# A change to a kernel

A Trainium2 kernel in raw Bass. Each change is traced through the code before it is run; then its result is given, and at the end why.

## The kernel

This version passes the check below. Lines that stand in the diff are not repeated here, as marked.

~~~python
import concourse.bass as bass
from concourse import mybir
from contextlib import ExitStack
TABLES = 26
F = TABLES + 1
D = 128
BATCH = 2048
N1, N2 = 512, 256
S, J = 4, 64
BLOCK = S * J
BLOCKS = BATCH // BLOCK
HALVES = BLOCK // 128
GM = S * F
GW = F - 1
# ... lines 15 to 25 stand in the diff
    for g, n in GROUPS:
        out.append(at)
        at += n * (g + n - 1)
    return out, at
GROUP_AT, ZUSED = group_columns()
ZC = 3
ZW = ZC * 128
A_UNITS = [[("onehot", n) for n in range(NO // 2)],
           [("rows", p) for p in range(6)] + [("bottom", 0)] + [("rows", p) for p in range(6, NR)]]
NA = [len(units) for units in A_UNITS]
C_UNITS = [("columns", q) for q in range(9)] + [("chunk", c) for c in range(ZC)] + \
          [("layer1", 0), ("layer1", 1), ("layer2", 0), ("layer3", 0)]
NC = len(C_UNITS) // 2
NHI = ZC + 4
GSETS = 8
STEPS = [("onehot", 0), ("C", 0), ("C", 1), ("rows", 0), ("C", 2), ("C", 3), ("onehot", (1, 0, 4)), ("C", 4), ("C", 5),
         ("onehot", (1, 4, 8)), ("C", 6), ("C", 7), ("rows", 1), ("C", 8), ("onehot", 2), ("C", 9), ("rows", 2), ("C", 10),
         ("onehot", 3), ("C", 11), ("rows", 3), ("C", 12), ("rows", 4), ("C", 13), ("rows", 5), ("onehot", 4),
         ("bottom", 0), ("onehot", (5, 0, 2)), ("rows", 6), ("C", 14), ("rows", 7), ("onehot", (5, 2, 5)), ("rows", 8),
         ("onehot", (5, 5, 8)), ("rows", 9), ("C", 15)] + [("B", k) for k in range(GSETS)]
FIRST_STEPS = [("onehot", 0), ("rows", 0), ("onehot", 1), ("rows", 1), ("onehot", 2), ("rows", 2), ("onehot", 3),
               ("rows", 3), ("onehot", 4), ("rows", 4), ("onehot", 5), ("rows", 5), ("bottom", 0)] + \
# ... lines 48 to 56 stand in the diff
    ACT = mybir.ActivationFunctionType
    ctx = ExitStack()
    with ctx:
        def sb(name, shape, dt=fp32):
            return ctx.enter_context(nc.sbuf_tensor(name, shape, dt))
        def pb(name, shape):
            return ctx.enter_context(nc.psum_tensor(name, shape, fp32))
        def sem(name):
            return ctx.enter_context(nc.semaphore(name))
# ... lines 66 to 74 stand in the diff
        ident = sb("ident", [128, 128])
        XT = sb("XT", [128, J, S, F])
        bottom_hi = sb("bottom_hi", [128, BLOCK], fp32r)
        bottom_lo = sb("bottom_lo", [128, BLOCK], fp32r)
        gram = sb("gram", [GM, J, GW])
# ... lines 80 to 90 stand in the diff
        w2_lo = sb("w2_lo", [128, N1 // 128, N2], fp32r)
# ... lines 92 to 97 stand in the diff
        idx_ready = [sem(f"idx_ready{i}") for i in range(2)]
# ... lines 99 to 106 stand in the diff
        raw_split = sem("raw_split")
        consts_ready = sem("consts_ready")
        vocab_ready = sem("vocab_ready")
        weights_ready = sem("weights_ready")
        pads_set = sem("pads_set")
        a_full = [sem(f"a_full{i}") for i in range(2)]
        a_done = [sem(f"a_done{i}") for i in range(2)]
        g_full = sem("g_full")
        g_part = [sem(f"g_part_{e}") for e in ("vector", "scalar")]
        g_done = [sem(f"g_done{e}") for e in ("vector", "scalar")]
        c_full = [sem(f"c_full{i}") for i in range(2)]
# ... lines 118 to 124 stand in the diff
                return XT_by_feature[:, 0:1, :, :], psA[1][:, 0:BLOCK].rearrange("p (f s j) -> p f s j", s=S, j=J)
            a, b = ROWS[n] if kind == "rows" else ONEHOT[2 * n:2 * n + 2]
            src = psA[kind == "rows"][:, 0:2 * BLOCK].rearrange("p (f s j) -> p f s j", s=S, j=J)
            return XT_by_feature[:, a + 1:b + 2:b - a, :, :], src
        def a_count(bank, unit, m):
            return m * NA[bank] + (A_UNITS[bank].index(unit) + 1)
        def as_register(engine, count):
            return count if isinstance(count, int) else engine.to_reg(count)
# ... lines 133 to 145 stand in the diff
            def load_idx(m, at, parity):
                sp.dma_start(idx[parity][:, :, :], ids[bass.ds(at, BLOCK), :].rearrange(
                    "(h p) f -> p h f", p=128)).then_inc(idx_ready[parity], 16)
            def load_bottom(at):
                sp.dma_start(bottom_rows[:, :, :], bottom[bass.ds(at, BLOCK), :].rearrange(
                    "(h p) d -> p h d", p=128)).then_inc(bottom_ready, 16)
            def load_ids(i, at):
                sp.dma_start(ids_bc[:, i, :], ids_by_table[BY_ONEHOT[i]:BY_ONEHOT[i] + 1, bass.ds(at, BLOCK)]
                             .partition_broadcast(128)).then_inc(ids_ready[i], 16)
# ... lines 155 to 162 stand in the diff
                    src = w1_pieces[n - NO - 3] if n > NO + 2 else w2.rearrange("(t p) n -> p t n", p=128)
                    sp.dma_start(raw[:, n % RAW, :].rearrange("p (t n) -> p t n", t=src.shape[1]),
                                 src).then_inc(raw_ready[n % RAW], 32)
            load_idx(0, 0, 0)
            load_piece(0)
            sp.dma_start(vocab_sb[0:VP, :], vocab).then_inc(vocab_ready, 16)
            load_ids(0, 0)
            load_ids(1, 0)
            load_piece(1)
            sp.dma_start(ident[:, :], identity).then_inc(consts_ready, 16)
            load_piece(2)
            for i in range(2, NO + 2):
                load_ids(i, 0)
            load_idx(1, BLOCK, 1)
# ... lines 177 to 209 stand in the diff
                pool.wait_ge(idx_ready[parity], (visit + 1) * 16)
                for p, pair in enumerate(ROWS):
                    if p == EXTRA and not reuse:
                        continue
                    if reuse:
                        count = as_register(pool, a_count(1, ("rows", p), m - 1))
# ... lines 216 to 221 stand in the diff
                                bass.IndirectOffsetOnAxis(ap=idx[parity][:, h, t:t + 1], axis=0),
                            ).then_inc(rows_ready[p], 16)
            gather_block(0, 0, 0, reuse=False)
            gather_block(1, 1, 0)
            with pool.Fori(1, BLOCKS // 2) as i:
                gather_block(i * 2, 0, i)
# ... lines 228 to 233 stand in the diff
                        pe.wait_ge(a_done[0], a_count(0, ("onehot", t // 2), m) - 1)
# ... lines 235 to 246 stand in the diff
                pe.wait_ge(a_done[1], a_count(1, ("bottom", 0), m) - 1)
                if first:
                    pe.wait_ge(consts_ready, 16)
                pe.wait_ge(bottom_ready, (m + 1) * 16)
                for h in range(HALVES):
                    last = nc.tensor.transpose(psA[1][:, h * 128:(h + 1) * 128], bottom_rows[:, h, :], ident[:, :])
                last.then_inc(a_full[1], 1)
            def extra_tables(m):
                pe.wait_ge(a_done[1], a_count(1, ("rows", EXTRA), m) - 1)
# ... lines 256 to 277 stand in the diff
                    for i in range(2):
                        pe.wait_ge(a_done[i], (m + 1) * NA[i])
                if not first or k >= 2:
                    for e in range(2):
                        pe.wait_ge(g_done[e], m * GSETS + k - 1)
                for i in range(8):
                    last = nc.tensor.matmul(psG[k % 2][0:GM, i // 4, (i % 4) * S * GW:(i % 4 + 1) * S * GW],
                                            XT[:, 8 * k + i, :, :].rearrange("p s f -> p (s f)"), XT[:, 8 * k + i, :, 1:F],
                                            start=True, stop=True)
                last.then_inc(g_full, 1)
            def layer(out_rows, w_hi, w_lo, n, features, chunks, ends):
                columns = slice(n * 128, (n + 1) * 128)
                products = [p for t in chunks for hi, lo in [features[t]]
                            for p in ((w_hi[:, t, columns], hi), (w_hi[:, t, columns], lo), (w_lo[:, t, columns], hi))]
                for q, (w, x) in enumerate(products):
                    last = nc.tensor.matmul(out_rows, w, x, start=(ends[0] and q == 0),
                                            stop=(ends[1] and q == len(products) - 1))
                return last
            def phase_c(u, m, first):
                kind, n = C_UNITS[u]
                bank = psC[u % 2]
                bank_free = as_register(pe, m * NC + u // 2)
                if kind == "columns":
                    grams_there = as_register(pe, (m + 1) * GSETS)
                    pe.wait_ge(consts_ready, 16)
                    if n == 0:
                        for i in range(2):
                            pe.wait_ge(g_done[i], grams_there)
                elif kind == "chunk":
                    columns_there = [as_register(pe, m * NC + 5 - i) for i in range(2)]
                    pe.wait_ge(pads_set, 1)
                    if n == 0:
                        for i in range(2):
                            pe.wait_ge(c_done[i], columns_there[i])
                if not first or u >= 2:
                    pe.wait_ge(c_done[u % 2], bank_free)
                if kind == "columns":
                    g0, count = GROUPS[n]
                    for i in range(count):
                        last = nc.tensor.transpose(bank[0:J, i * GM:(i + 1) * GM], gram[:, :, g0 - 1 + i],
                                                   ident[0:GM, 0:GM])
                elif kind == "chunk":
                    for s in range(S):
                        last = nc.tensor.transpose(bank[:, s * J:(s + 1) * J], pairs[:, s, n * 128:(n + 1) * 128],
                                                   ident[0:J, 0:J])
                elif kind == "layer1":
# ... lines 324 to 330 stand in the diff
                    chunk_order = (ZC, 0, 1, 2)
                    for i in range(2):
                        for t in chunk_order:
                            if n == 0 and i == 0 and t < ZC:
                                unit = C_UNITS.index(("chunk", t))
                                pe.wait_ge(c_done[unit % 2], m * NC + (unit // 2 + 1))
                            last = layer(bank[:, i * BLOCK:(i + 1) * BLOCK], w1_hi, w1_lo, 2 * n + i, features,
                                         [t], (t == chunk_order[0], t == chunk_order[-1]))
                elif kind == "layer2":
                    features = [(h1_hi[:, t, :], h1_lo[:, t, :]) for t in range(N1 // 128)]
                    for i in range(2):
                        for t in range(N1 // 128):
                            if i == 0 and t % 2 == 0:
                                pe.wait_ge(h1_split, m * 2 + (t // 2 + 1))
                            elif i == 0:
                                pe.wait_ge(c_done[t // 2], m * NC + 7)
                            last = layer(bank[:, i * BLOCK:(i + 1) * BLOCK], w2_hi, w2_lo, i, features,
                                         [t], (t == 0, t == N1 // 128 - 1))
                else:
                    pe.wait_ge(c_done[0], m * NC + 8)
                    for t in range(N2 // 128):
# ... lines 352 to 358 stand in the diff
                    elif step == "onehot":
                        if isinstance(n, tuple):
                            onehot_table(n[0], m, first, range(n[1], n[2]))
# ... lines 362 to 378 stand in the diff
            rows_to = F * (s + 1)
            src = psG[k % 2][0:rows_to, b, 0:4 * S * GW].rearrange("p (j s g) -> p j s g", s=S, g=GW)[:, :, s, :]
            return gram[0:rows_to, 8 * k + 4 * b:8 * k + 4 * b + 4, :], src
        def parts(k, s, m):
            return (m * GSETS + k) * (S - 1) + (S - s)
        def pair_views(n):
            g0, count = GROUPS[n]
            width = g0 + count - 1
            src = psC[n % 2][0:J, 0:count * GM].rearrange("p (g s f) -> p g s f", s=S, f=F)[:, :, :, 0:width]
            dst = pairs[:, :, GROUP_AT[n]:GROUP_AT[n] + count * width].rearrange("p s (g f) -> p g s f", g=count)
            return dst, src
# ... lines 390 to 406 stand in the diff
                if VK - 1 in slices:
                    last.then_inc(onehot_made[t], 1)
            def split_piece(n):
                hi, lo, lanes = PIECES[n]
                dve.wait_ge(hi_made, n + 1)
                nc.vector.tensor_tensor(lo, raw[0:lanes, n % RAW, :], hi.bitcast(fp32),
                                        ALU.subtract).then_inc(raw_split, 1)
            def phase_a(n, m):
                dve.wait_ge(a_full[0], a_count(0, ("onehot", n), m))
                dst, src = xt_views("onehot", n)
                nc.vector.tensor_copy(dst, src).then_inc(a_done[0], 1)
            def bottom_output(m):
                dve.wait_ge(a_done[1], a_count(1, ("bottom", 0), m))
                nc.vector.tensor_tensor(bottom_lo[:, :].rearrange("p (s j) -> p s j", s=S),
                                        XT[:, :, :, 0].rearrange("p j s -> p s j"),
                                        bottom_hi[:, :].bitcast(fp32).rearrange("p (s j) -> p s j", s=S),
                                        ALU.subtract).then_inc(bottom_split, 1)
            def phase_b(k, m):
                dve.wait_ge(g_full, m * GSETS + k + 1)
                for s in reversed(range(S)):
                    dst, src = gram_views(k, 0, s)
                    if s < S - 1:
                        dve.wait_ge(g_part[0], parts(k, s + 1, m))
                    nc.vector.tensor_copy(dst, src).then_inc(g_part[0] if s else g_done[0], 1)
            def phase_c(u, m):
                kind, n = C_UNITS[u]
                if kind == "chunk":
                    dve.wait_ge(c_hi_made, m * NHI + n + 1)
                    nc.vector.tensor_tensor(pairs_lo[:, n, :], psC[u % 2][:, 0:BLOCK],
                                            pairs_hi[:, n, :].bitcast(fp32), ALU.subtract).then_inc(c_done[u % 2], 1)
                elif kind == "layer1":
                    for i in range(2):
                        dve.wait_ge(c_hi_made, m * NHI + (ZC + 2 * n + i + 1))
                        nc.vector.tensor_tensor(h1_lo[:, 2 * n + i, :], h1[:, i, :], h1_hi[:, 2 * n + i, :].bitcast(fp32),
                                                ALU.subtract).then_inc(c_done[u % 2] if i else h1_split, 1)
                elif u % 2 == 0:
                    dve.wait_ge(c_full[0], m * NC + u // 2 + 1)
                    if kind == "columns":
                        dst, src = pair_views(n)
                        last = nc.vector.tensor_copy(dst, src)
                    else:
                        for i in range(2):
                            last = nc.vector.tensor_scalar(h2[:, i, :], psC[0][:, i * BLOCK:(i + 1) * BLOCK],
                                                           b2_sb[:, i:i + 1], 0.0, ALU.add, ALU.max)
                    last.then_inc(c_done[0], 1)
            def first_block():
                dve.wait_ge(vocab_ready, 16)
                for t in range(NO + 2):
                    split_piece(t)
                    make_onehot(t, 0, first=True)
                    if t in (2, 4):
                        phase_a((t - 2) // 2, 0)
                    if t == NO:
                        bottom_output(0)
# ... lines 461 to 480 stand in the diff
                    elif step == "bottom":
                        bottom_output(m)
                    elif step == "B":
                        phase_b(n, m)
# ... lines 485 to 494 stand in the diff
        def _(act):
            def split_piece(n):
                hi, lo, lanes = PIECES[n]
                act.wait_ge(raw_ready[n % RAW], (n // RAW + 1) * 32)
                nc.scalar.copy(hi, raw[0:lanes, n % RAW, :]).then_inc(hi_made, 1)
            def phase_a(kind, n, m):
                act.wait_ge(a_full[1], a_count(1, (kind, n), m))
                if kind == "bottom":
                    nc.scalar.copy(bottom_hi[:, :], psA[1][:, 0:BLOCK])
                dst, src = xt_views(kind, n)
                nc.scalar.copy(dst, src).then_inc(a_done[1], 1)
            def phase_b(k, m):
                act.wait_ge(g_full, m * GSETS + k + 1)
                for s in reversed(range(S)):
                    dst, src = gram_views(k, 1, s)
# ... lines 510 to 516 stand in the diff
                    nc.scalar.copy(pairs_hi[:, n, :], psC[u % 2][:, 0:BLOCK]).then_inc(c_hi_made, 1)
                elif kind == "layer1":
                    act.wait_ge(c_full[u % 2], m * NC + u // 2 + 1)
                    if n == 1:
                        act.wait_ge(c_done[0], m * NC + 7)
                    for i in range(2):
                        for h in (h1[:, i, :], h1_hi[:, 2 * n + i, :]):
                            last = nc.scalar.activation(h, psC[u % 2][:, i * BLOCK:(i + 1) * BLOCK],
                                                        ACT.Relu, bias=b1_sb[:, 2 * n + i:2 * n + i + 1])
                        last.then_inc(c_hi_made, 1)
                elif u % 2 == 1:
                    act.wait_ge(c_full[1], m * NC + u // 2 + 1)
                    if kind == "columns":
# ... lines 530 to 560 stand in the diff
        width = g0 + count - 1
        for i in range(count):
            for f in range(g0 + i):
                rows[at + i * width + f] = f * F - f * (f + 1) // 2 + (g0 + i - f - 1)
    pairs = F * (F - 1) // 2
    return rows + list(range(pairs, pairs + D))
def kernel(**inputs):
    import numpy as np
    import concourse.bacc as bacc
    from concourse.bass_utils import run_bass_kernel_spmd as run
    nc = bacc.Bacc("TRN2", target_bir_lowering=False, num_devices=1)
    src = np.array(w1_rows())
    w1 = np.zeros((ZW + D, N1), inputs["W_top1"].dtype)
    w1[src >= 0] = np.asarray(inputs["W_top1"])[src[src >= 0]]
    arrays = {
        "bottom": inputs["r_bottom_output"],
        "ids": inputs["ids"],
        "ids_by_table": np.asarray(inputs["ids"]).T,
        **{f"tbl_{t}": inputs[f"tbl_{t}"] for t in range(TABLES)},
        "w1": w1,
        "b1": np.asarray(inputs["b_top1"]).reshape(N1 // 128, 128).T,
        "w2": inputs["W_top2"],
        "b2": np.asarray(inputs["b_top2"]).reshape(N2 // 128, 128).T,
        "w3": np.asarray(inputs["W_top3"]).reshape(N2 // 128, 128).T,
        "identity": np.eye(128, dtype=np.float32),
        "vocab": np.arange(VP * VK, dtype=np.float32).reshape(VP, VK),
    }
    arrays = {f"in_{k}": np.ascontiguousarray(a) for k, a in arrays.items()}
    aps = {k[3:]: nc.dram_tensor(k, a.shape, mybir.dt.from_np(a.dtype), kind="ExternalInput").ap()
           for k, a in arrays.items()}
    out = nc.dram_tensor("out_y", (BATCH, 1), mybir.dt.float32, kind="ExternalOutput").ap()
    dlrm_tower(nc, aps["bottom"], aps["ids"], aps["ids_by_table"], [aps[f"tbl_{t}"] for t in range(TABLES)],
               aps["w1"], aps["b1"], aps["w2"], aps["b2"], aps["w3"], aps["identity"], aps["vocab"], out)
    return run(nc, [arrays], core_ids=[0]).results[0]["out_y"]
~~~

## The check

Each version is built for the chip and then run in the instruction-level simulator with its race detector on. The run must end, and the outputs must be finite and agree with the reference within bounds. A version can fail by a data race, a semaphore race, a deadlock, NaN or inf, wrong values, a read of memory that it has not written, or a refusal by the build. The simulator fills memory that was never written with NaN and refuses most reads of bytes that still belong to an earlier tile.

## Change 1, to the kernel above

~~~diff
--- before.py
+++ after.py
@@ -15,11 +15,13 @@
 ONEHOT = [6, 7, 8, 9, 10, 12]
 RAW = 3
 VP, VK = 125, 8
-BUFFER = [0, 1, 2, 3, 0, 1, 2, 3]
+BUFFER = [0, 1, 2, 3, 0, 1, 2, 3, 2]
 ROWS = [(0, 1), (2, 3), (4, 5), (11, 13), (14, 15), (17, 18), (16, 21), (19, 20), (22, 23), (24, 25)]
 NO, NR = len(ONEHOT), len(ROWS)
 EXTRA = 6
-BY_ONEHOT = ONEHOT + list(ROWS[EXTRA])
+SHARED = 8
+SHARED_TABLE = NO + 2
+BY_ONEHOT = ONEHOT + list(ROWS[EXTRA]) + [ROWS[SHARED][0]]
 GROUPS = [(g, 3) for g in range(1, 25, 3)] + [(25, 2)]
 def group_columns():
     at, out = 0, []
@@ -48,9 +50,10 @@
               [("rows", p) for p in range(EXTRA, NR)] + [("B", k) for k in range(GSETS)]
 LAST_OF_UNIT = [(1, 4, 8), 3, (5, 5, 8)]
 ALL = range(VK)
-MAKE = {("C", 12): [(4, 0, ALL)], ("C", 13): [(5, 0, ALL)], ("bottom", 0): [(2, 1, ALL)], ("rows", 6): [(3, 1, ALL)],
-        ("C", 15): [(0, 1, ALL)], **{("B", k): [(1, 1, [k])] for k in range(GSETS)}}
-MADE_AHEAD = 4
+MAKE = {**{("C", k): [(2, 0, [k])] for k in range(VK)}, ("C", 12): [(4, 0, ALL)], ("C", 13): [(5, 0, ALL)],
+        ("bottom", 0): [(SHARED_TABLE, 0, ALL)], ("rows", 6): [(3, 1, ALL)], ("C", 15): [(0, 1, ALL)],
+        **{("B", k): [(1, 1, [k])] for k in range(GSETS)}}
+MADE_AHEAD = (3, 0, 1)
 def dlrm_tower(nc, bottom, ids, ids_by_table, tables, w1, b1, w2, b2, w3, identity, vocab, out):
     fp32, fp32r, i32 = mybir.dt.float32, mybir.dt.float32r, mybir.dt.int32
     ALU = mybir.AluOpType
@@ -66,9 +69,8 @@
         idx = [sb(f"idx{i}", [128, HALVES, TABLES], i32) for i in range(2)]
         rows = sb("rows", [128, NR, 2, HALVES, D])
         bottom_rows = sb("bottom_rows", [128, HALVES, D])
-        ids_bc = sb("ids_bc", [128, NO + 2, BLOCK], i32)
+        ids_bc = sb("ids_bc", [128, len(BY_ONEHOT), BLOCK], i32)
         onehot = sb("onehot", [128, max(BUFFER) + 1, VK, BLOCK], fp32r)
-        raw = sb("raw", [128, RAW, VK * D])
         table_hi = sb("table_hi", [128, NO, VK * D], fp32r)
         table_lo = sb("table_lo", [128, NO, VK * D], fp32r)
         vocab_sb = sb("vocab_sb", [128, VK])
@@ -80,11 +82,11 @@
         pairs = sb("pairs", [J, S, ZW])
         pairs_hi = sb("pairs_hi", [128, ZC, BLOCK], fp32r)
         pairs_lo = sb("pairs_lo", [128, ZC, BLOCK], fp32r)
-        h1 = sb("h1", [128, 2, BLOCK])
         h1_hi = sb("h1_hi", [128, N1 // 128, BLOCK], fp32r)
         h1_lo = sb("h1_lo", [128, N1 // 128, BLOCK], fp32r)
         h2 = sb("h2", [128, N2 // 128, BLOCK])
-        y = raw[0:1, 0:BATCH // (VK * D), :].rearrange("p a b -> p (a b)")
+        h1 = h2
+        y = sb("y", [1, 2, BLOCK])
         w1_hi = sb("w1_hi", [128, N1 // 128, N1], fp32r)
         w1_lo = sb("w1_lo", [128, N1 // 128, N1], fp32r)
         w2_hi = sb("w2_hi", [128, N1 // 128, N2], fp32r)
@@ -92,6 +94,9 @@
         w3_sb = sb("w3_sb", [128, N2 // 128])
         b1_sb = sb("b1_sb", [128, N1 // 128])
         b2_sb = sb("b2_sb", [128, N2 // 128])
+        with nc.sbuf_tensor("raw", [128, RAW, VK * D], fp32) as raw:
+            pass
+        shared = sb("shared", [128, 2, VK * D], fp32r)
         psA = [pb(f"psA{i}", [128, 512]) for i in range(2)]
         psG = [pb(f"psG{i}", [128, 2, 512]) for i in range(2)]
         psC = [pb(f"psC{i}", [128, 512]) for i in range(2)]
@@ -99,8 +104,8 @@
         rows_ready = [sem(f"rows_ready{p}") for p in range(NR)]
         bottom_ready = sem("bottom_ready")
         bottom_split = sem("bottom_split")
-        ids_ready = [sem(f"ids_ready{i}") for i in range(NO + 2)]
-        onehot_made = [sem(f"onehot_made{t}") for t in range(NO + 2)]
+        ids_ready = [sem(f"ids_ready{i}") for i in range(len(BY_ONEHOT))]
+        onehot_made = [sem(f"onehot_made{t}") for t in range(len(BY_ONEHOT))]
         onehot_used = [sem(f"onehot_used{t}") for t in range(NO)]
         raw_ready = [sem(f"raw_ready{i}") for i in range(RAW)]
         hi_made = sem("hi_made")
@@ -118,7 +123,7 @@
         c_hi_made = sem("c_hi_made")
         h1_split = sem("h1_split")
         c_done = [sem(f"c_done{i}") for i in range(2)]
-        out_done = sem("out_done")
+        out_done = [sem(f"out_done{i}") for i in range(2)]
         XT_by_feature = XT[:, :, :, :].rearrange("p j s f -> p f s j")
         def xt_views(kind, n):
             if kind == "bottom":
@@ -133,13 +138,17 @@
         def table_parts(t):
             if t < NO:
                 return table_hi[0:VP, t, :], table_lo[0:VP, t, :]
+            if t == SHARED_TABLE:
+                return [shared[0:VP, i, :] for i in (0, 1)]
             at = 2 * (t - NO)
             return [w[0:VP, at:at + 2, :].rearrange("p t n -> p (t n)") for w in (w1_hi, w1_lo)]
         def two_d(w):
             return w.rearrange("p t n -> p (t n)")
         w1_pieces = w1.rearrange("(i t p) n -> i p t n", i=2, p=128)
         PIECES = [(*table_parts(t), VP) for t in range(NO + 2)] + [(two_d(w2_hi[:, :, :]), two_d(w2_lo[:, :, :]), 128)] + \
-                 [(two_d(w1_hi[:, i:i + 2, :]), two_d(w1_lo[:, i:i + 2, :]), 128) for i in (0, 2)]
+                 [(two_d(w1_hi[:, i:i + 2, :]), two_d(w1_lo[:, i:i + 2, :]), 128) for i in (0, 2)] + \
+                 [(*table_parts(SHARED_TABLE), VP)]
+        assert (len(PIECES) - 1) % RAW == RAW - 1
         block = ctx.enter_context(nc.Block())
         @block.sync
         def _(sp):
@@ -155,8 +164,8 @@
             def load_piece(n):
                 if n >= RAW:
                     sp.wait_ge(raw_split, n - RAW + 1)
-                if n < NO + 2:
-                    src = tables[BY_ONEHOT[n]].rearrange("(p k) d -> p (k d)", k=VK)
+                if n < NO + 2 or n == len(PIECES) - 1:
+                    src = tables[BY_ONEHOT[min(n, SHARED_TABLE)]].rearrange("(p k) d -> p (k d)", k=VK)
                     sp.dma_start(raw[0:112, n % RAW, :], src[0:112, :]).then_inc(raw_ready[n % RAW], 16)
                     sp.dma_start(raw[112:VP, n % RAW, :], src[112:VP, :]).then_inc(raw_ready[n % RAW], 16)
                 else:
@@ -177,33 +186,46 @@
             load_bottom(0)
             for n in range(RAW, NO + 2):
                 load_piece(n)
-            for i in range(MADE_AHEAD):
+            for i in (2,) + MADE_AHEAD:
                 sp.wait_ge(onehot_made[i], 1)
                 load_ids(i, BLOCK)
+            load_ids(SHARED_TABLE, BLOCK)
             for n in range(NO + 2, len(PIECES)):
                 load_piece(n)
             sp.dma_start(w3_sb[:, :], w3).then_inc(weights_ready, 16)
             sp.dma_start(b1_sb[:, :], b1).then_inc(weights_ready, 16)
             sp.dma_start(b2_sb[:, :], b2).then_inc(weights_ready, 16)
-            def refill(m, parity, more=2):
-                for i in range(MADE_AHEAD, NO):
-                    sp.wait_ge(onehot_made[i], m + 1)
-                    load_ids(i, (m + 1) * BLOCK)
+            def store_y(m, parity):
+                sp.wait_ge(c_done[1], (m + 1) * NC)
+                sp.dma_start(out[bass.ds(m * BLOCK, BLOCK), :].rearrange("b o -> o b"),
+                             y[:, parity, :]).then_inc(out_done[parity], 16)
+            def refill(m, i, odd, running=True, more=2):
+                for t in (2, 4, 5)[not running:]:
+                    sp.wait_ge(onehot_made[t], m + 1)
+                    load_ids(t, (m + 1) * BLOCK)
                 sp.wait_ge(a_full[1], a_count(1, ("bottom", 0), m))
                 load_bottom((m + 1) * BLOCK)
+                if odd:
+                    sp.wait_ge(onehot_made[SHARED_TABLE], i + 1)
+                    load_ids(SHARED_TABLE, (m + 2) * BLOCK)
                 if more >= 2:
-                    for i in (2, 3, 0, 1):
-                        sp.wait_ge(onehot_made[i], m + 2)
-                        load_ids(i, (m + 2) * BLOCK)
+                    for t in MADE_AHEAD:
+                        sp.wait_ge(onehot_made[t], m + 2)
+                        load_ids(t, (m + 2) * BLOCK)
                     sp.wait_ge(rows_ready[NR - 1], (m + 1) * 64)
-                    load_idx(m + 2, (m + 2) * BLOCK, parity)
-            with sp.Fori(0, BLOCKS // 2 - 1) as i:
-                refill(i * 2, 0)
-                refill(i * 2 + 1, 1)
-            refill(BLOCKS - 2, 0, 1)
-            sp.wait_ge(c_done[1], BLOCKS * NC)
-            sp.dma_start(out.rearrange("b o -> o b"), y[:, :]).then_inc(out_done, 16)
-            sp.wait_ge(out_done, 16)
+                    load_idx(m + 2, (m + 2) * BLOCK, odd)
+                if running:
+                    store_y(m - 1, 1 - odd)
+            refill(0, 0, 0, running=False)
+            refill(1, 0, 1)
+            with sp.Fori(1, BLOCKS // 2 - 1) as i:
+                refill(i * 2, i, 0)
+                refill(i * 2 + 1, i, 1)
+            refill(BLOCKS - 2, BLOCKS // 2 - 1, 0, more=1)
+            store_y(BLOCKS - 2, 0)
+            store_y(BLOCKS - 1, 1)
+            for parity in range(2):
+                sp.wait_ge(out_done[parity], BLOCKS // 2 * 16)
         @block.gpsimd
         def _(pool):
             def gather_block(m, parity, visit, reuse=True):
@@ -216,6 +238,8 @@
                         pool.wait_ge(idx_ready[parity], 16)
                         pool.wait_ge(a_full[1], count)
                     for n, t in enumerate(pair):
+                        if (p, n) == (SHARED, 0) and parity == 1:
+                            continue
                         for h in range(HALVES):
                             nc.gpsimd.indirect_dma_start(
                                 rows[:, p, n, h, :], None, tables[t],
@@ -228,6 +252,12 @@
                 gather_block(i * 2 + 1, 1, i)
         @block.tensor
         def _(pe):
+            def onehot_products(features, t, slices):
+                for k in slices:
+                    for q, part in enumerate(table_parts(t)):
+                        last = nc.tensor.matmul(features, part[:, k * D:(k + 1) * D], onehot[0:VP, BUFFER[t], k, :],
+                                                start=(k == 0 and q == 0), stop=(k == VK - 1 and q == 1))
+                return last
             def onehot_table(t, m, first, slices=ALL):
                 if 0 in slices:
                     if t % 2 == 0 and not (first and t == 0):
@@ -235,12 +265,7 @@
                     if first:
                         pe.wait_ge(raw_split, t + 1)
                     pe.wait_ge(onehot_made[t], m + 1)
-                for k in slices:
-                    for part in (table_hi, table_lo):
-                        last = nc.tensor.matmul(psA[0][:, t % 2 * BLOCK:(t % 2 + 1) * BLOCK],
-                                                part[0:VP, t, k * D:(k + 1) * D], onehot[0:VP, BUFFER[t], k, :],
-                                                start=(k == 0 and part is table_hi),
-                                                stop=(k == VK - 1 and part is table_lo))
+                last = onehot_products(psA[0][:, t % 2 * BLOCK:(t % 2 + 1) * BLOCK], t, slices)
                 if VK - 1 in slices:
                     last.then_inc(a_full[0] if t % 2 == 1 else onehot_used[t], 1)
             def bottom_output(m, first):
@@ -256,22 +281,27 @@
                 for i, t in enumerate((NO, NO + 1)):
                     pe.wait_ge(raw_split, t + 1)
                     pe.wait_ge(onehot_made[t], 1)
-                    for k in range(VK):
-                        for q, part in enumerate(table_parts(t)):
-                            last = nc.tensor.matmul(psA[1][:, i * BLOCK:(i + 1) * BLOCK], part[:, k * D:(k + 1) * D],
-                                                    onehot[0:VP, BUFFER[t], k, :],
-                                                    start=(k == 0 and q == 0), stop=(k == VK - 1 and q == 1))
+                    last = onehot_products(psA[1][:, i * BLOCK:(i + 1) * BLOCK], t, ALL)
                 last.then_inc(a_full[1], 1)
-            def gathered_rows(p, m, first):
+            def gathered_rows(p, m, i, odd, first):
                 if not (first and p == 0):
                     pe.wait_ge(a_done[1], a_count(1, ("rows", p), m) - 1)
                 if first:
                     pe.wait_ge(consts_ready, 16)
-                pe.wait_ge(rows_ready[p], (m + (p != EXTRA)) * 64)
-                for i in range(2):
+                if p == SHARED and odd:
+                    pe.wait_ge(raw_split, len(PIECES))
+                    pe.wait_ge(onehot_made[SHARED_TABLE], i + 1)
+                    onehot_products(psA[1][:, 0:BLOCK], SHARED_TABLE, ALL)
+                if p == EXTRA:
+                    pe.wait_ge(rows_ready[p], m * 64)
+                elif p == SHARED:
+                    pe.wait_ge(rows_ready[p], i * 96 + (96 if odd else 64))
+                else:
+                    pe.wait_ge(rows_ready[p], (m + 1) * 64)
+                for n in range(1 if p == SHARED and odd else 0, 2):
                     for h in range(HALVES):
-                        last = nc.tensor.transpose(psA[1][:, (i * HALVES + h) * 128:(i * HALVES + h + 1) * 128],
-                                                   rows[:, p, i, h, :], ident[:, :])
+                        last = nc.tensor.transpose(psA[1][:, (n * HALVES + h) * 128:(n * HALVES + h + 1) * 128],
+                                                   rows[:, p, n, h, :], ident[:, :])
                 last.then_inc(a_full[1], 1)
             def phase_b(k, m, first):
                 if k == 0:
@@ -324,7 +354,7 @@
                     if n == 0:
                         pe.wait_ge(bottom_split, m + 1)
                         if first:
-                            pe.wait_ge(raw_split, len(PIECES))
+                            pe.wait_ge(raw_split, len(PIECES) - 1)
                             pe.wait_ge(weights_ready, 3 * 16)
                     features = [(pairs_hi[:, t, :], pairs_lo[:, t, :]) for t in range(ZC)] + \
                                [(bottom_hi[:, :], bottom_lo[:, :])]
@@ -352,7 +382,7 @@
                         last = nc.tensor.matmul(bank[0:1, 0:BLOCK], w3_sb[:, t:t + 1], h2[:, t, :],
                                                 start=(t == 0), stop=(t == N2 // 128 - 1))
                 last.then_inc(c_full[u % 2], 1)
-            def block_steps(m, first=False, second=False):
+            def block_steps(m, i, odd, first=False, second=False):
                 for step, n in FIRST_STEPS if first else STEPS:
                     if first and (step, n) == ("rows", EXTRA):
                         extra_tables(m)
@@ -362,17 +392,18 @@
                         else:
                             onehot_table(n, m, first)
                     elif step == "rows":
-                        gathered_rows(n, m, first)
+                        gathered_rows(n, m, i, odd, first)
                     elif step == "bottom":
                         bottom_output(m, first)
                     elif step == "B":
                         phase_b(n, m, first)
                     elif not first:
                         phase_c(n, m - 1, second)
-            block_steps(0, first=True)
-            block_steps(1, second=True)
-            with pe.Fori(2, BLOCKS) as m:
-                block_steps(m)
+            block_steps(0, 0, 0, first=True)
+            block_steps(1, 0, 1, second=True)
+            with pe.Fori(1, BLOCKS // 2) as i:
+                block_steps(i * 2, i, 0)
+                block_steps(i * 2 + 1, i, 1)
             for u in range(len(C_UNITS)):
                 phase_c(u, BLOCKS - 1, False)
         def gram_views(k, b, s):
@@ -390,17 +421,25 @@
         @block.vector
         def _(dve):
             nc.vector.memset(pairs[:, :, ZUSED:], 0.0).then_inc(pads_set, 1)
-            def make_onehot(t, m, slices=ALL, first=False):
-                before = [u for u in range(NO + 2 if first else NO) if BUFFER[u] == BUFFER[t]]
-                at = before.index(t)
+            def make_onehot(t, m, slices=ALL, first=False, visit=None):
                 if 0 in slices:
-                    dve.wait_ge(ids_ready[t], (m + 1) * 16)
-                if 0 in slices and not (first and at == 0):
-                    used, of_block = (before[at - 1], m) if at else (before[-1], m - 1)
-                    if used % 2 == 1:
-                        dve.wait_ge(a_full[0], a_count(0, ("onehot", used // 2), of_block))
+                    dve.wait_ge(ids_ready[t], (m + 1 if visit is None else visit + 1) * 16)
+                if 0 in slices and not (first and t < 4):
+                    if t == SHARED_TABLE:
+                        dve.wait_ge(onehot_used[2], m + 1)
+                    elif t == 2 and not first:
+                        dve.wait_ge(a_full[1], a_count(1, ("rows", SHARED), m - 1))
+                    elif t == 3 and not first:
+                        dve.wait_ge(a_full[0], a_count(0, ("onehot", 1), m - 1))
+                    elif t >= 4:
+                        if t % 2 == 1:
+                            dve.wait_ge(a_full[0], a_count(0, ("onehot", (t - 4) // 2), m))
+                        else:
+                            dve.wait_ge(onehot_used[t - 4], m + 1)
+                    elif t == 0:
+                        dve.wait_ge(onehot_used[4], m)
                     else:
-                        dve.wait_ge(onehot_used[used], of_block + 1)
+                        dve.wait_ge(a_full[0], a_count(0, ("onehot", 2), m - 1))
                 for k in slices:
                     last = nc.vector.tensor_scalar(onehot[0:VP, BUFFER[t], k, :], ids_bc[0:VP, t, :],
                                                    vocab_sb[0:VP, k:k + 1], None, ALU.is_equal)
@@ -461,20 +500,24 @@
                 phase_a(2, 0)
                 split_piece(NO + 2)
                 dve.wait_ge(a_full[1], a_count(1, ("rows", EXTRA), 0))
-                make_onehot(2, 1)
                 make_onehot(3, 1)
                 split_piece(NO + 3)
                 make_onehot(0, 1)
                 split_piece(NO + 4)
+                dve.wait_ge(raw_split, len(PIECES) - 1)
+                split_piece(NO + 5)
                 for k in range(GSETS):
                     make_onehot(1, 1, [k])
                     phase_b(k, 0)
-            def block_steps(m, second=False, final=False):
+            def block_steps(m, i, odd, second=False, final=False):
                 if second:
                     dve.wait_ge(weights_ready, 3 * 16)
                 for step, n in STEPS:
                     for t, ahead, slices in MAKE.get((step, n), []):
-                        if not (final and ahead):
+                        if t == SHARED_TABLE:
+                            if odd:
+                                make_onehot(t, m, visit=i)
+                        elif not (final and ahead):
                             make_onehot(t, m + ahead, slices)
                     if step == "onehot" and n in LAST_OF_UNIT:
                         phase_a(LAST_OF_UNIT.index(n), m)
@@ -485,10 +528,12 @@
                     elif step == "C":
                         phase_c(n, m - 1)
             first_block()
-            block_steps(1, second=True)
-            with dve.Fori(2, BLOCKS - 1) as m:
-                block_steps(m)
-            block_steps(BLOCKS - 1, final=True)
+            block_steps(1, 0, 1, second=True)
+            with dve.Fori(1, BLOCKS // 2 - 1) as i:
+                block_steps(i * 2, i, 0)
+                block_steps(i * 2 + 1, i, 1)
+            block_steps(BLOCKS - 2, BLOCKS // 2 - 1, 0)
+            block_steps(BLOCKS - 1, BLOCKS // 2 - 1, 1, final=True)
             for u in range(len(C_UNITS)):
                 phase_c(u, BLOCKS - 1)
         @block.scalar
@@ -510,7 +555,7 @@
                     if s < S - 1:
                         act.wait_ge(g_part[1], parts(k, s + 1, m))
                     nc.scalar.copy(dst, src).then_inc(g_part[1] if s else g_done[1], 1)
-            def phase_c(u, m):
+            def phase_c(u, m, visit, parity):
                 kind, n = C_UNITS[u]
                 if kind == "chunk":
                     act.wait_ge(c_full[u % 2], m * NC + u // 2 + 1)
@@ -530,31 +575,38 @@
                         dst, src = pair_views(n)
                         last = nc.scalar.copy(dst, src)
                     else:
-                        last = nc.scalar.copy(y[:, bass.ds(m * BLOCK, BLOCK)], psC[1][0:1, 0:BLOCK])
+                        if not (isinstance(visit, int) and visit == 0):
+                            act.wait_ge(out_done[parity], visit * 16)
+                        last = nc.scalar.copy(y[:, parity, :], psC[1][0:1, 0:BLOCK])
                     last.then_inc(c_done[1], 1)
-            def block_steps(m, first=False, second=False):
+            def block_steps(m, i, odd, first=False, second=False):
                 if second:
                     act.wait_ge(weights_ready, 3 * 16)
                 if first:
                     for n in range(4):
                         split_piece(n)
                 SPLIT_HERE = [("rows", 1), ("rows", 2), ("rows", 3), ("rows", 4), ("rows", EXTRA),
-                              ("rows", EXTRA + 2), ("rows", EXTRA + 3)]
+                              ("rows", EXTRA + 2), ("rows", EXTRA + 3), ("B", 0)]
                 for step, n in FIRST_STEPS if first else STEPS:
                     if first and (step, n) in SPLIT_HERE:
+                        if n == 0:
+                            act.wait_ge(raw_split, len(PIECES) - 2)
                         split_piece(4 + SPLIT_HERE.index((step, n)))
                     if step in ("rows", "bottom"):
                         phase_a(step, n, m)
                     elif step == "B":
                         phase_b(n, m)
                     elif step == "C" and not first:
-                        phase_c(n, m - 1)
-            block_steps(0, first=True)
-            block_steps(1, second=True)
-            with act.Fori(2, BLOCKS) as m:
-                block_steps(m)
+                        phase_c(n, m - 1, i if odd else i - 1, 1 - odd)
+            block_steps(0, 0, 0, first=True)
+            block_steps(1, 0, 1, second=True)
+            block_steps(2, 1, 0)
+            block_steps(3, 1, 1)
+            with act.Fori(2, BLOCKS // 2) as i:
+                block_steps(i * 2, i, 0)
+                block_steps(i * 2 + 1, i, 1)
             for u in range(len(C_UNITS)):
-                phase_c(u, BLOCKS - 1)
+                phase_c(u, BLOCKS - 1, BLOCKS // 2 - 1, 1)
 def w1_rows():
     rows = [-1] * ZW
     for (g0, count), at in zip(GROUPS, GROUP_AT):
~~~

### Trace

1. Hunks in order.
 - Constants: `BUFFER[8] = 2`, `SHARED = 8`, `SHARED_TABLE = 8`; `BY_ONEHOT` gains table 22.
 - `MAKE`: table 2 is made in block m at C0..C7; table 8 is made at "bottom"; `MADE_AHEAD = (3, 0, 1)`.
 - SBUF: `ids_bc` has 9 slots; `h1 = h2`; `y` is [1, 2, 256]; `raw` is released at once and `shared` is allocated after it.
 - Semaphores: ninth `ids_ready` and `onehot_made`; `out_done` becomes two.
 - `PIECES` grows to 12; `load_piece` handles n = 11.
 - SP: `store_y`, new `refill`. Pool: rows 8, n = 0 skipped on odd blocks.
 - PE: `onehot_products`, a mixed `gathered_rows`, loop over block pairs.
 - DVE: explicit waits in `make_onehot`, `split_piece(11)`, paired loop.
 - ACT: `split_piece(11)` at ("B", 0), a wait on `out_done`, paired loop.

2. Space, bytes per partition. idx 416, rows 20480, bottom_rows 1024, ids_bc 9216, onehot 32768, tables 49152, vocab 32, ident 512, XT 27648, bottom hi/lo 2048, gram 6656, pairs 6144, pairs hi/lo 6144, h1 hi/lo 8192, h2 2048, y 2048, w1 16384, w2 8192, small weights 32, raw 12288. Total: 211424. The Trainium skill's SBUF page gives about 208 KiB usable after the DMA scratch, 212992. It fits with about 1,300 bytes left. `shared` is 8192, less than raw's 12288, so the peak is raw's.

3. Does `shared` destroy live raw data? If it takes raw's freed start, it covers slots 0 and 1 (4096 bytes each). Piece 11 uses slot 11 % 3 = 2, as the assert demands, which lies beyond it. Slot 0 last holds piece 9, slot 1 piece 10. ACT writes `shared[:, 0]` after `act.wait_ge(raw_split, len(PIECES) - 2)` = 10, so pieces 0..9 are split by DVE. DVE writes `shared[:, 1]` after `dve.wait_ge(raw_split, len(PIECES) - 1)` = 11, and ACT's own read of piece 10 precedes `hi_made` 11. Both halves are covered.

4. Loading piece 11: SP waits for raw_split 9, so piece 8, the previous user of slot 2, is finished. Slot 2 collects pieces 2, 5, 8, 11 at 32 each; ACT waits (11 // 3 + 1) * 32 = 128. The two DMAs of 16 supply the last 32.
 `tables[BY_ONEHOT[8]]` is table 22. Its row count is not printed; the rearrangement needs it to match 125 × 8.

5. Could the first block deadlock? `SPLIT_HERE` gives pieces 4..11 at rows 1, 2, 3, 4, 6, 8, 9 and B0. ACT at B0 waits for split 9 on DVE; DVE's split 9 needs `hi_made` 10, which ACT gave at rows 8. DVE split 10 needs ACT's rows 9 step, also earlier. Then DVE split 11 needs ACT's B0. No wait points forward.

6. Buffer 2. Block 0: t=2, then t=6 after `onehot_used[2] >= 1`. Block 1: t=2 slice 0 waits for `a_count(1, ("rows", 8), 0)` = 10, past `extra_tables`, which read t=6. Table 8 in block 1 waits for `onehot_used[2] >= 2`, so PE has read table 2. Block 2's t=2 waits for rows 8 of block 1 (11 + 10 = 21), whose transposes follow the table 8 matmuls; PE completes matmuls in order. Block 7's table 8 is made by the final call since the `SHARED_TABLE` branch ignores `final`. No overwrite is early.

7. Other buffers. Buffer 0: t=0 of block m waits for `onehot_used[4] >= m`; t=4 waits for `onehot_used[0] >= m + 1`. Buffer 1: t=1 waits for unit 2 of m-1, t=5 for unit 0 of m. Buffer 3: t=3 waits for unit 1 of m-1; in block 0, t=7's reading is covered by DVE's wait for rows EXTRA before `make_onehot(3, 1)`. Counts of `NA[0]` = 3 agree.

8. Index copies. Table 2: block 0 gives 16, block 1 is loaded by `(2,) + MADE_AHEAD` giving 32; `refill(0, running=False)` therefore takes only (4, 5). `refill(1)` waits `onehot_made[2] >= 2` and loads block 2. `refill(6)` loads block 7. Table 8: block 1 initially; odd refills 1, 3, 5 wait for counts 1, 2, 3 and load blocks 3, 5, 7. DVE waits (visit + 1) * 16. Tables 3, 0, 1 reach block 7 through `refill(5)`.

9. Does SP's order starve DVE? Table 2 of block m needs `refill(m - 1)` to start, hence `refill(m - 2)` to end. That waits for onehots of block m-1 (made in block m-2), rows 9 of block m-2, and `store_y(m - 3)`, whose unit 15 runs during block m-2. None depends on block m.

10. Rows 8 counts. An even block adds 64, an odd one 32. PE waits i * 96 + 64, then i * 96 + 96: for i = 0, 64 and 96; for i = 1, 160 and 192; for i = 3, 352 and 384. Can increments of a later block fill an earlier wait? Pool waits for PE's previous rows 8 before reuse, so only one block's gathers are in flight.

11. PSUM on odd blocks: table 22 accumulates in psA[1] columns 0..255 after the `a_done[1]` wait; its 16 matmuls start and stop. Two transposes then write columns 256..511. Clearing has_written bits in that bank leaves data, as the Trainium skill's PSUM page states, and the sum is already complete. `xt_views` places half 0 at table 22's feature, so the values match.

12. `h1 = h2`. Does DVE write h2 while h1 is read? PE layer 2 waits at t=3 for `c_done[1] >= m * NC + 7`, DVE's last h1 read, before `c_full[0]` lets DVE write h2. Does ACT overwrite h2 before layer 3 reads it? ACT itself waits at unit 15 for layer 3's `c_full[1]`, before the next block's layer 1. Both directions hold.

13. `y`. ACT block m passes visit i or i-1 with parity 1 - odd: block 1 writes y of block 0 (visit 0), block 2 y of 1 (visit 0), block 3 y of 0's slot (wait 16), final visit 3 (wait 48). The stores made then are visits 0..2 of that parity. SP stores after `(m + 1) * NC`; unit 15 is the eighth increment of c_done[1] per block. ACT's wait for block m-2's store needs only `refill(m - 1)`, which finishes without ACT's unit 15 of m. The last waits ask 4 * 16 = 64 each.

14. Layer 1 now waits for `raw_split` 11, covering w1 pieces 9 and 10; PE asks 12 before reading `shared`. Hi of 11 is implied by DVE's `hi_made` 12. Operands are SBUF fp32r as for the other tables, all at partition 0.

15. Weighing: no fault was found. The riskiest access is ACT and DVE writing `shared` over raw's bytes; the two `raw_split` waits of 10 and 11 close it. Residual doubt lies in table 22's unseen size, the tight space, and use of `raw` after release. The forecast is a pass.

Verdict before the run: it passes the check (chance of passing: 82 in 100).

### Result

The version passed the check.

## Why change 1 passed

A near version failed with a data race:

~~~text
RaceCondition: Single-core race (core 0)
WRITE(shared) without proper synchronization with prior op READ(raw) which is DVE instruction #96, but this WRITE is only synchronized with DVE instructions through #87.
Prior Instruction I-2872 : DVE TensorTensor wait:S[hi_made]>=11 out=[dt.float32r@w1_lo_set+1024:[[2048, 128], [1, 1024]]] in=[dt.float32@raw_set+1024:[[3072, 128], [1, 1024]], dt.float32@w1_hi_set+1024:[[2048, 128], [1, 1024]]] op=AluOpType.subtract  update:S[raw_split]++1
[cut]
~~~

From that version to this one (the hunks that bear on the fault; 6 others are left out):

~~~diff
--- before.py
+++ after.py
@@ -504,4 +505,5 @@
                 make_onehot(0, 1)
                 split_piece(NO + 4)
+                dve.wait_ge(raw_split, len(PIECES) - 1)
                 split_piece(NO + 5)
                 for k in range(GSETS):
~~~

The riskiest place is `shared`, allocated after the `raw` context has closed. The race report shows that the two overlap. With `shared` at raw's start, `shared[:, 0]` and `shared[:, 1]` cover raw slots 0 and 1, last read for pieces 9 and 10.

The near version lacked `dve.wait_ge(raw_split, len(PIECES) - 1)`. Its prior read, I-2872, waits for `hi_made` 11 and reads `raw_set+1024`: DVE's split of piece 10, from slot 1. The message does not print the writer. The repair identifies it: the added wait stands on DVE just before `split_piece(NO + 5)`, whose low-half write is DVE's only write to `shared`, and ACT's write does not depend on that wait.

That write's only wait was `hi_made` 12. Behind it stands ACT's `act.wait_ge(raw_split, len(PIECES) - 2)`, value 10, which reaches only the split of piece 9. The eight instructions of `make_onehot(0, 1)` lie between the two splits, so piece 9 as #87 and piece 10 as #96 fit exactly. The added wait for 11 orders the read before the write, while ACT's wait for 10 protects slot 0.

The deciding rule comes from the message: queue order on DVE does not count as synchronisation for this write after a read. The Trainium skill's VectorE page measures same-engine read-after-write only, so whether the near version would fail on a chip is not shown.

The trace in hindsight. The forecast was right. Step 3 decided it: it placed `shared` over slots 0 and 1, named pieces 9 and 10 as their last contents, and closed both halves with the waits of 10 and 11. The near version's report confirms the overlap that step 3 stated with "If".

The pass settles the doubts of steps 2, 4 and 15: the build accepted the space, table 22 fitted the 125 by 8 view, and `raw` could still be used after its release. Step 4 rested on a row count that is not printed.

To carry over. When a buffer is laid over the released bytes of another, find the last reader of every overlapped slot and a semaphore wait, or for a reader on the writer's own engine a wait or an explicit drain, before each new write, even when reader and writer are both on VectorE.
